# A change to a kernel

A Trainium2 kernel in raw Bass. Each change is traced through the code before it is run; then its result is given, and at the end why.

## The inputs

From the reference program:

~~~python
kernel_name = 'mk_vit_tower_cls_d2_tok_img768_r4_66144b'
~~~

The reference program's inputs, by name, type and shape:

~~~text
x: float32 [32, 3, 64, 64]
cls_tok: float32 [1, 1, 192]
L0_tok_W: float32 [192, 768]
L0_tok_b: float32 [192]
L0_attn_w_qkv: float32 [192, 576]
L0_attn_b_qkv: float32 [576]
L0_attn_w_l: float32 [12, 12]
L0_attn_b_l: float32 [12]
L0_attn_w_w: float32 [12, 12]
L0_attn_b_w: float32 [12]
L0_attn_w_proj: float32 [192, 192]
L0_attn_b_proj: float32 [192]
L0_ffn_norm_scale: float32 [192]
L0_ffn_gate_w: float32 [16, 192]
L0_ffn_gate_b: float32 [16]
L0_ffn_mlp1_w: float32 [16, 768, 192]
L0_ffn_mlp1_b: float32 [16, 768]
L0_ffn_mlp2_w: float32 [16, 192, 384]
L0_ffn_mlp2_b: float32 [16, 192]
L1_attn_Wb: float32 [192, 192]
L1_attn_bb: float32 [192]
L1_attn_Wd: float32 [192, 1]
L1_attn_bd: float32 [1]
L1_attn_Wi: float32 [192, 192]
L1_attn_bi: float32 [192]
L1_attn_gamma: float32 [192]
L1_attn_beta: float32 [192]
L1_ffn_router_w: float32 [192, 8]
L1_ffn_wi: float32 [8, 192, 768]
L1_ffn_wo: float32 [8, 768, 192]
~~~

## The kernel

This version passes the check below. Parts that the changes do not touch are left out, as marked.

~~~python
# ... lines 1 to 3 stand in the diff
F32 = mybir.dt.float32
F32R = mybir.dt.float32r
ALU = mybir.AluOpType
ACT = mybir.ActivationFunctionType
AX_X = mybir.AxisListType.X
IMAGES, PATCHES, DIM = 32, 16, 192
SEQ = PATCHES + 1
TOKENS = IMAGES * SEQ
IMG_TILE = 7
TILE = IMG_TILE * SEQ
NTILES = -(-IMAGES // IMG_TILE)
TILE_IMGS = [min(IMG_TILE, IMAGES - IMG_TILE * i) for i in range(NTILES)]
ROWS = [n * SEQ for n in TILE_IMGS]
HALF = TOKENS // 2
KA, KB = 128, DIM - 128
PIX = 768
PIXC = PIX // 128
HEADS, HDIM = 12, 16
HG = HEADS // 2
HROWS = HG * SEQ
HD = HG * HDIM
E0, F0, TOPK = 16, 384, 4
E1, F1 = 8, 768
C0, C1 = F0 // 128, F1 // 128
W1C = 768
W2C0, W2C1 = C0 * DIM, C1 * DIM
NBLK = DIM // 3
LIMIT = 7.0
# ... lines 32 to 36 left out
def layout(blocks):
    at, out = 0, {}
# ... lines 39 to 51 left out
def build(nc, xp, tokw, rows, pk1, pk2, w0, w1, out):
    ctx = ExitStack()
    with ctx:
        def sb(name, shape, dt=F32, stack=ctx):
            return stack.enter_context(nc.sbuf_tensor(name, shape, dt))
        def sem(name):
            return ctx.enter_context(nc.semaphore(name))
        pk2_sb = sb("pk2_sb", [128, PK2_COLS])
        rows_sb = sb("rows_sb", [16, RW_COLS])
        ident = sb("ident", [128, 128])
# ... lines 62 to 76 left out
        gexp = sb("gexp", [128, NTILES, E0])
        top8 = sb("top8", [128, NTILES, 8])
        above = sb("above", [128, NTILES, E0])
        equal = sb("equal", [128, NTILES, E0])
        same = [sb(f"same{k}", [128, NTILES, E0]) for k in range(2)]
        count = sb("count", [128, NTILES])
        comb = sb("comb", [128, NTILES, E0])
# ... lines 84 to 90 stand in the diff
        xb_hi = sb("xb_hi", [128, TOKENS], F32R)
        xb_hl = sb("xb_hl", [128, TOKENS], F32R)
        raw1 = [sb(f"raw1_{k}", [128, 2 * W1C]) for k in range(2)]
        raw2 = [sb(f"raw2_{k}", [128, W2C1]) for k in range(2)]
        w1_hi = [sb(f"w1_hi{k}", [128, 2 * W1C], F32R) for k in range(2)]
        w1_lo = [sb(f"w1_lo{k}", [128, 2 * W1C], F32R) for k in range(2)]
# ... lines 97 to 133 left out
        prod = sb("prod", [128, 3, 4, IMAGES // 2], stack=scan)
        hz = sb("hz", [128, 3, TOKENS], stack=scan)
        scan.close()
        hid_hi = [sb(f"hid_hi{k}", [128, C1, TOKENS], F32R) for k in range(2)]
        hid_lo = [sb(f"hid_lo{k}", [128, C1, TOKENS], F32R) for k in range(2)]
# ... lines 139 to 147 stand in the diff
            return pk1_sb[0:r, a:a + n]
        def p2(name, r=128):
            a, n = PK2[name]
            return pk2_sb[0:r, a:a + n]
        def rw(name, r=1):
            a, n = RW[name]
            return rows_sb[0:r, a:a + n]
        def tile_cols(i):
            return slice(TILE * i, TILE * i + ROWS[i])
# ... lines 157 to 166 left out
        smax_ready, lg_shift, exp_ready, ssum_ready, srec_ready, prob_ready = (
            sem(n) for n in ("smax_ready", "lg_shift", "exp_ready", "ssum_ready", "srec_ready", "prob_ready"))
        wmix_ready, mix_mm, abd_ready, proj_mm, h1_ready = (
            sem(n) for n in ("wmix_ready", "mix_mm", "abd_ready", "proj_mm", "h1_ready"))
        ssq_ready, rms_sd, rms_rs, t_ready = (sem(n) for n in ("ssq_ready", "rms_sd", "rms_rs", "t_ready"))
        xhi = [sem(f"xhi{k}") for k in range(2)]
        xlo = [sem(f"xlo{k}") for k in range(2)]
        xhl = [sem(f"xhl{k}") for k in range(2)]
# ... lines 175 to 185 stand in the diff
        scan_step = [sem(f"scan_step{k}") for k in range(2)]
        base2_ready, hz_act, hz_dve, ht_mm, ht_ready, h3_ready = (
# ... lines 188 to 208 stand in the diff
        @block.sync
        def _(sp):
            sp.dma_start(tokw_sb[:], tokw.rearrange("p (c d) -> p c d", d=DIM)).then_inc(tokw_in, 16)
            for i in range(NTILES):
                cols = slice(PIXC * TILE * i, PIXC * (TILE * i + ROWS[i]))
                sp.dma_start(xp_sb[:, cols], xp[:, cols]).then_inc(xp_in[i], 16)
            sp.dma_start(pk1_sb[:], pk1).then_inc(pk1_in, 16)
            sp.dma_start(rows_sb[:], rows).then_inc(rows_in, 16)
# ... lines 217 to 222 left out
            def load2(layer, dram, e, k):
                n = layer["W2"]
                sp.dma_start(raw2[k][:, 0:n], dram[bass.ds(e, 1), :, 2 * W1C:2 * W1C + n].rearrange("a p c -> (a p) c"))\
                  .then_inc(layer["s"]["raw2"][k], 16)
            for n, layer in enumerate(LAYERS):
                s = layer["s"]
                for k in range(2):
                    if n:
                        sp.wait_ge(LAYERS[0]["s"]["w1_hi"], 2 * (E0 - 1 + k))
                        sp.wait_ge(LAYERS[0]["s"]["w1_lo"], 2 * (E0 - 1 + k))
# ... lines 233 to 239 stand in the diff
                        sp.wait_ge(s["w1_hi"], 4 * i + 2 * k + 2)
# ... lines 241 to 247 stand in the diff
                sp.dma_start(out[tile_cols(i), :], h[0:ROWS[i], i, :]).then_inc(stored, 16)
            sp.wait_ge(stored, 16 * NTILES)
        @block.scalar
        def _(act):
            act.dma_start(ident[:], pk1[:, 0:128]).then_inc(ident_in, 16)
# ... lines 253 to 270 left out
            def split_w1(layer, e, k, pair, reused):
                s = layer["s"]
                act.wait_ge(s["raw1"][k], 16 * pair + 16)
                if reused:
                    act.wait_ge(s["up"], 6 * e - 6)
                for a in (0, W1C):
                    act.activation(w1_hi[k][:, a:a + W1C], raw1[k][:, a:a + W1C], ACT.Copy).then_inc(s["w1_hi"], 1)
            def split_w2(layer, e, k, pair, reused):
                s = layer["s"]
                act.wait_ge(s["raw2"][k], 16 * pair + 16)
                if reused:
                    act.wait_ge(s["down"], NTILES * e - NTILES)
                act.activation(w2_hi[k][:, 0:layer["W2"]], raw2[k][:, 0:layer["W2"]], ACT.Copy).then_inc(s["w2_hi"], 1)
# ... lines 284 to 298 left out
            def mixed_out(n):
                act.wait_ge(lg_mm, n + 1)
                at = QUARTERS[n]
                act.activation(lg[0:HROWS, at, :], ps[0:HROWS, 4 + at, 0:HALF], ACT.Identity,
                               bias=p1("bl")[0:HROWS, at // 2:at // 2 + 1]).then_inc(lg_ready, 1)
# ... lines 304 to 319 left out
            split_w1(LAYERS[0], 1, 1, 0, False)
            evac_transposed(1, 0)
            act.wait_ge(ssq_ready, 4)
            act.wait_ge(cleared, CLEARED)
            act.activation(roots[:], squares[:], ACT.Sqrt, bias=eps_col).then_inc(rms_sd, 1)
            evac_transposed(2, 0, 128)
            split_x(0, 2)
# ... lines 327 to 372 stand in the diff
                bank, a = 2 * (n // 2) + half, 64 * (n % 2)
                act.wait_ge(wall_mm, bank + 1)
                return act.activation(dst, ps[a:a + 64, bank, 0:HALF], func, bias=p2("ball")[a:a + 64, n:n + 1])
            for c in range(3):
                wall_out(ACT.Identity, bvec[0:64, c, :], c, 0).then_inc(bvec_ready, 1)
# ... lines 378 to 385 left out
            for half in range(2):
                for c in range(2):
                    bank, a, o = 4 + half, 64 * c, 64 * half
                    act.wait_ge(wall_mm, bank + 1)
                    act.activation(rmat[o:o + 64, :, c, 3, :].rearrange("p t b -> p b t"),
                                   ps[a:a + 64, bank, 0:HALF].rearrange(halves, t=SEQ), ACT.Identity,
                                   bias=p2("ball")[a:a + 64, 4 + c:5 + c]).then_inc(inj_ready, 1)
# ... lines 393 to 411 left out
            def period1(p, k, pair, age, has_up, has_next):
                layer, s = LAYERS[1], moe[1]
                for j in range(C1 if has_up else 0):
                    act.wait_ge(s["up"], 6 * p + j + 1)
                    if j == 0 and age > 1:
                        act.wait_ge(s["down"], NTILES * p - NTILES)
                    slot = 2 * (j % 3)
                    act.activation(hid_hi[k][:, j, :].rearrange("p (a b) -> p a b", a=2), ps[:, slot:slot + 2, 0:HALF],
                                   ACT.Relu).then_inc(s["hid_hi"], 1)
                    if age == 0 and j == 2:
                        exps(1, E1)
                if has_next:
                    split_w1(layer, p + 2, k, pair + 1, True)
                if has_up:
                    split_w2(layer, p, k, pair, age > 1)
            periods(act, E1, period1)
        @block.gpsimd
        def _(pool):
# ... lines 430 to 450 left out
            def make_period(layer):
                def period(p, k, pair, age, has_up, has_next):
                    if has_next:
                        low_w1(layer, p + 2, k, pair + 1, True)
                    if has_up:
                        low_w2(layer, p, k, pair, age > 1)
                return period
            pool.wait_ge(pk1_in, 16)
            pool.wait_ge(ln[0]["xn"], NTILES)
            for i, r in enumerate(ROWS):
                pool.tensor_tensor(h[0:r, i, :], h[0:r, i, :], p1("bp", r), ALU.add).then_inc(hb_ready, 1)
            low_w1(LAYERS[0], 0, 0, 0, False)
            low_w1(LAYERS[0], 1, 1, 0, False)
# ... lines 464 to 470 stand in the diff
            for i, r in enumerate(ROWS):
                pool.tensor_tensor(h[0:r, i, :], h[0:r, i, :], xn[0:r, i, :], ALU.add).then_inc(hx_ready, 1)
                pool.wait_ge(hx_ready, NTILES + 2 + i)
                pool.tensor_tensor(h[0:r, i, :], h[0:r, i, :], p2("beta", r), ALU.add).then_inc(base2_ready, 1)
            pool.wait_ge(rot_step, DQ_STEP)
            pool.wait_ge(sin_ready, 2)
            pool.tensor_tensor(wq[:], dq[:], cos_h[:].unsqueeze(1).to_broadcast([128, 3, HALF]), ALU.mult)\
# ... lines 478 to 482 left out
        def _(dve):
# ... lines 484 to 491 left out
            def layer_norm(k, src, ready):
                s = ln[k]
                row_stats(k, src, ready)
                dve.wait_ge(s["sd"], 1)
                dve.reciprocal(rstd[:], sd[:]).then_inc(s["step"], 1)
                dve.wait_ge(s["step"], NTILES + 1)
                for i, r in enumerate(ROWS):
                    dve.tensor_scalar(xn[0:r, i, :], src[0:r, i, :], mv[0:r, i, 0:1], rstd[0:r, i:i + 1], ALU.subtract,
                                      ALU.mult).then_inc(s["xn"], 1)
# ... lines 501 to 510 left out
            def router(k, E, top, on_probs):
# ... lines 512 to 517 left out
                over = [128, NTILES, E]
                key = x if on_probs else g
                bound = top8[:, :, top - 1:top].to_broadcast(over)
                def each(v):
                    return v.unsqueeze(2).to_broadcast(over)
                def normalize(v):
                    step(dve.tensor_reduce(gsum[:], v, AX_X, ALU.add))
                    step(dve.reciprocal(grec[:], gsum[:]))
                def logits():
                    dve.wait_ge(s["mm"], NTILES)
                    bank = ps[:, 6, 0:NTILES * E].rearrange("p (t e) -> p t e", e=E)
                    for tiles, m in ((slice(0, 4), TILE), (slice(4, 5), ROWS[4])):
                        n[0] += 1
                        if k == 0:
                            dve.tensor_tensor(gl[0:m, tiles, 0:E], bank[0:m, tiles, :], p2("gb", m).unsqueeze(1)
                                              .to_broadcast([m, tiles.stop - tiles.start, E]), ALU.add).then_inc(s["step"], 1)
                        else:
                            dve.tensor_copy(gl[0:m, tiles, 0:E], bank[0:m, tiles, :]).then_inc(s["step"], 1)
                    dve.wait_ge(s["step"], n[0])
                    step(dve.tensor_reduce(gmax[:], g, AX_X, ALU.max))
                    dve.tensor_tensor(x, g, each(gmax[:]), ALU.subtract).then_inc(s["shift"], 1)
# ... lines 539 to 552 left out
                def places(d0, d1):
                    d = d0
                    while d < d1:
                        turn = (d.bit_length() - 1) % 2
                        a, b = same[turn], same[1 - turn]
                        dve.tensor_copy(b[:, :, 0:d], a[:, :, 0:d]).then_inc(s["step"], 1)
                        n[0] += 1
                        step(dve.tensor_tensor(b[:, :, d:E], a[:, :, d:E], a[:, :, 0:E - d], ALU.add))
                        d *= 2
                def weights():
# ... lines 563 to 568 left out
                    last = dve.tensor_tensor(c, place, x, ALU.mult)
# ... lines 570 to 659 left out
            for i, r in enumerate(ROWS):
                dve.wait_ge(ln[1]["xn"], i + 1)
                dve.scalar_tensor_tensor(xw[0:r, i, :], xn[0:r, i, :], rroots[0:r, 1, i:i + 1], p2("scale", r), ALU.mult,
                                         ALU.mult)\
                   .then_inc(t_ready, 1)
            b1v = b1x[:].rearrange("p (e j) -> p e j", j=6)
            p2b = p2("b1").rearrange("p (e j) -> p e j", j=6)
            dve.tensor_copy(b1v[:, :, 0:C0], p2b[:, :, 0:C0]).then_inc(b1_ready, 1)
# ... lines 668 to 752 stand in the diff
                n[0] += 1
                ins.then_inc(rot_step, 1)
            def step(ins):
                part(ins)
                dve.wait_ge(rot_step, n[0])
            part(dve.memset(hs[:, :, 3, :], 1.0))
            for c in range(3):
                bank, a = 2 * (c // 2) + 1, 64 * (c % 2)
# ... lines 761 to 833 left out
            for i, r in enumerate(ROWS):
                dve.wait_ge(t_ready, NTILES + i + 1)
                dve.scalar_tensor_tensor(h[0:r, i, :], xw[0:r, i, :], rstd[0:r, i:i + 1], h[0:r, i, :], ALU.mult, ALU.add)\
                   .then_inc(h3_ready, 1)
# ... lines 838 to 843 stand in the diff
                for j in range(C1):
                    if has_up:
                        dve.wait_ge(s["hid_hi"], C1 * p + j + 1)
                        if j == 0 and age > 1:
                            dve.wait_ge(s["down"], NTILES * p - NTILES)
                        slot = 2 * (j % 3)
                        dve.scalar_tensor_tensor(hid_lo[k][:, j, :].rearrange("p (a b) -> p a b", a=2),
                                                 ps[:, slot:slot + 2, 0:HALF], 0.0,
                                                 hid_hi[k][:, j, :].bitcast(F32).rearrange("p (a b) -> p a b", a=2),
                                                 ALU.max, ALU.subtract).then_inc(s["hid_lo"], 1)
                        if age == 0 and j == 1:
                            logits()
                        elif age == 0 and j == 3:
                            probs()
                        elif age == 0 and j == 5:
                            largest()
                        elif age == 1 and j == 2:
                            places(1, E1)
                        elif age == 1 and j == 5:
                            weights()
                            dve.wait_ge(rt[1]["comb"], 1)
                if age:
                    for i in range(NTILES):
                        add_expert(s, p, k, i, age)
            periods(dve, E1, period1)
        @block.tensor
        def _(pe):
            def transposes(k, src, ready, b0, twice):
                for i, r in enumerate(ROWS):
# ... lines 873 to 876 left out
                    ins = pe.transpose(ps[0:KB, b, c:c + r], src[0:r, i, 128:DIM], ident[0:r, 0:r])
                    if twice:
                        ins = pe.matmul(ps[KB:128, b, c:c + r], src[0:r, i, 128:DIM], ident[0:r, 0:r], start=True,
# ... lines 880 to 884 left out
            def group(dst, pairs):
                for n, (a, b) in enumerate(pairs):
                    ins = pe.matmul(dst, a, b, start=(n == 0), stop=(n == len(pairs) - 1), skip_group_check=True)
                return ins
# ... lines 889 to 953 left out
            def attend(i):
                r = ROWS[i]
                pe.wait_ge(abd_ready, i + 1)
                for q in range(HEADS // 2):
                    at = 32 * (q % 4)
                    b, c = (q // 4, 128 * i) if i < 4 else (2, 128 * (q // 4))
                    ins = group(ps[at:at + 32, b, c:c + r],
# ... lines 961 to 968 left out
            for i, r in enumerate(ROWS):
                group(ps[0:r, 3 + i, 0:DIM], [
                    (xt[0:KA, 0, tile_cols(i)], p1("wp_a")),
                    (xt[0:KB, 1, tile_cols(i)], p1("wp_b", KB))]).then_inc(proj_mm, 1)
            transposes(2, xw, lambda i: pe.wait_ge(t_ready, i + 1), 0, True)
            xt_ready(2)
            pe.wait_ge(pk2_in, 16)
            pe.wait_ge(h1_ready, NTILES)
            for i, r in enumerate(ROWS):
# ... lines 978 to 1005 stand in the diff
                                            stop=(n == len(parts) - 1), skip_group_check=True)
                    ins.then_inc(s["up"], 1)
            def down(layer, p, k, age, has_up):
                s, C, b = layer["s"], layer["C"], 1 - k
                pe.wait_ge(s["hid_lo"], C * p)
                pe.wait_ge(s["w2_hi"], p)
# ... lines 1012 to 1021 stand in the diff
                    for c in range(C):
                        w = slice(c * DIM, (c + 1) * DIM)
                        pairs += [(hid_hi[b][:, c, tile_cols(i)], w2_hi[b][:, w]), (hid_hi[b][:, c, tile_cols(i)], w2_lo[b][:, w]),
                                  (hid_lo[b][:, c, tile_cols(i)], w2_hi[b][:, w])]
                    group(ps[0:r, DOWN_BANKS[i], 0:DIM], pairs).then_inc(s["down"], 1)
# ... lines 1027 to 1058 stand in the diff
                for hh in range(2):
                    w = slice(2 * n * NBLK, min(2 * n + 2, 7) * NBLK)
                    at = ps[0:128, 2 * n + hh, 0:HALF] if n < 3 else ps[hh * 64:(hh + 1) * 64, 6, 0:HALF]
                    group(at, [(p2(name, kk)[:, w], xt[0:kk, kc, hh * HALF:(hh + 1) * HALF])
                               for kc, (name, kk) in enumerate((("wall_a", KA), ("wall_b", KB)))]).then_inc(wall_mm, 1)
            pe.wait_ge(hz_act, 3)
            pe.wait_ge(hz_dve, 3)
            pe.wait_ge(hx_ready, NTILES + 1)
            pe.wait_ge(inj_ready, 5)
            for i, r in enumerate(ROWS):
                a, b = tile_cols(i).start, tile_cols(i).stop
                for c in range(3):
                    at = ps[0:r, i, c * NBLK:(c + 1) * NBLK]
                    if b <= HALF:
                        ins = pe.transpose(at, hz[0:64, c, a:b], ident[0:64, 0:64])
                    elif a >= HALF:
                        ins = pe.transpose(at, hz[64:128, c, a:b], ident[64:128, 64:128])
                    else:
                        ins = pe.matmul(at, hz[:, c, a:b], p2("sel"), start=True, stop=True, skip_group_check=True)
                ins.then_inc(ht_mm, 1)
            transposes(4, xn, lambda i: pe.wait_ge(ln[4]["xn"], i + 1), 5, True)
            xt_ready(4)
            for i, r in enumerate(ROWS):
                group(ps[0:r, 6, i * E1:(i + 1) * E1], [
# ... lines 1083 to 1089 stand in the diff
        second = np.zeros((128, w.shape[1]), w.dtype)
        second[0:KB] = w[KA:DIM]
        return w[0:KA], second
    def every_row(v):
        return np.broadcast_to(v[None], (128, DIM))
    def pack(where, cols, parts, n=128):
        out = np.zeros((n, cols), np.float32)
        for name, (at, width) in where.items():
# ... lines 1098 to 1101 left out
    cols = np.zeros((PIX, IMAGES, SEQ), x.dtype)
    cols[:, :, 1:] = x
    cols = cols.reshape(PIXC, 128, TOKENS).transpose(1, 0, 2)
# ... lines 1105 to 1117 left out
    at = np.arange(HROWS)
# ... lines 1119 to 1141 left out
    def expert_blocks(first, second):
        E, C = first.shape[0], second.shape[1] // 128
        tail = first[:, KA:DIM]
# ... lines 1145 to 1164 left out
~~~

## The check

Each version is built for the chip and then run in the instruction-level simulator with its race detector on. The run must end, and the outputs must be finite and agree with the reference within bounds. A version can fail by a data race, a semaphore race, a deadlock, NaN or inf, wrong values, a read of memory that it has not written, or a refusal by the build. The simulator fills memory that was never written with NaN and refuses most reads of bytes that still belong to an earlier tile. The race detector takes semaphore waits and drains, with what follows from them, as order. Queue order serves between TensorE's matmuls and transposes, except in the row-tile case below; on another engine it does not order a compute instruction's write after an earlier compute instruction's read, whatever the distance. It also counts as data races, when nothing orders them, two engines on one PSUM bank and 32-partition quadrant, reads included; two matmuls from different row tiles of one tiling mode into one bank and quadrant; and two Pool instructions in which different Q7 cores both read or both write the same 16 partitions, the cores being counted from each operand's start partition. A wait on an engine's compute instruction covers its earlier compute instructions. Most reads of SBUF or PSUM bytes last written under another tensor's name are refused, padding included.

## Change 1, to the kernel above

~~~diff
--- before.py
+++ after.py
@@ -1,3 +1,4 @@
+import math
 from contextlib import ExitStack
 import concourse.bass as bass
 from concourse import mybir
@@ -84,7 +85,7 @@
         eps_t = sb("eps_t", [128, 1])
         hpi_t = sb("hpi_t", [128, 1])
         eps_col, half_pi_col = eps_t[:, 0:1], hpi_t[:, 0:1]
-        comb_t = sb("comb_t", [16, NTILES, 128])
+        comb_t = sb("comb_t", [16, TOKENS])
         b1x = sb("b1x", [128, E0 * 6])
         xa_hi = sb("xa_hi", [128, TOKENS], F32R)
         xa_lo = sb("xa_lo", [128, TOKENS], F32R)
@@ -139,9 +140,10 @@
         w2_hi = [sb(f"w2_hi{k}", [128, W2C1], F32R) for k in range(2)]
         w2_lo = [sb(f"w2_lo{k}", [128, W2C1], F32R) for k in range(2)]
         lin = sb("lin", [128, C0, TOKENS])
-        glu = sb("glu", [128, C0, TOKENS])
         gact = sb("gact", [128, C0, TOKENS])
-        aval = sb("aval", [128, C0, TOKENS])
+        comb_bc = sb("comb_bc", [128, E0, TOKENS])
+        acc = sb("acc", [128, 2, TOKENS])
+        comb_dram = nc.dram_tensor("comb_dram", (E0, TOKENS), F32).ap()
         ps = ctx.enter_context(nc.psum_tensor("ps", [128, 8, 512], F32))
         def p1(name, r=128):
             a, n = PK1[name]
@@ -175,11 +177,14 @@
         rt = [dict(mm=sem(f"rt{k}_mm"), step=sem(f"rt{k}_step"), shift=sem(f"rt{k}_shift"), exp=sem(f"rt{k}_exp"),
                    comb=sem(f"rt{k}_comb")) for k in range(2)]
         b1_ready, hx_ready, hb_ready, bw_in = (sem(n) for n in ("b1_ready", "hx_ready", "hb_ready", "bw_in"))
-        ct_mm, ct_ready, b2_mm, base_ready = (sem(n) for n in ("ct_mm", "ct_ready", "b2_mm", "base_ready"))
+        ct_mm, ct_ready, acc_ready, ot_mm, h2_ready = (sem(n) for n in ("ct_mm", "ct_ready", "acc_ready", "ot_mm", "h2_ready"))
+        comb_out = sem("comb_out")
+        comb_in = [sem(f"comb_in{k}") for k in range(3)]
         moe = [dict(raw1=[sem(f"m{k}_raw1_{j}") for j in range(2)], raw2=[sem(f"m{k}_raw2_{j}") for j in range(2)],
-                    **{n: sem(f"m{k}_{n}") for n in ("w1_hi", "w1_lo", "w2_hi", "w2_lo", "up", "glu", "lin", "clamp",
-                                                     "gact", "aval", "hid_hi", "hid_lo", "down", "y")})
-               for k in range(2)]
+                    **{n: sem(f"m{k}_{n}") for n in names})
+               for k, names in enumerate((
+                   ("w1_hi", "w1_lo", "w2_hi", "w2_lo", "up", "gact", "lin", "scaled", "clamp", "aval", "hid_hi", "hid_lo", "down"),
+                   ("w1_hi", "w1_lo", "w2_hi", "w2_lo", "up", "hid_hi", "hid_lo", "down", "y")))]
         wall_mm, bvec_ready, dec_ready, inj_ready = (sem(n) for n in ("wall_mm", "bvec_ready", "dec_ready", "inj_ready"))
         nsq_ready, norm_ready, ang_ready, sin_ready, rot_step, wq_ready = (
             sem(n) for n in ("nsq_ready", "norm_ready", "ang_ready", "sin_ready", "rot_step", "wq_ready"))
@@ -188,21 +193,24 @@
             sem(n) for n in ("base2_ready", "hz_act", "hz_dve", "ht_mm", "ht_ready", "h3_ready"))
         stored = sem("stored")
         DOWN_BANKS = (0, 1, 2, 6, 7)
-        BIAS_BANKS = (5, 3, 4, 5, 3)
+        ACC_BANKS = (0, 1, 2, 3)
+        OUT_BANKS = (4, 5, 6, 7, 0)
         QUARTERS = (0, 2, 1, 3)
         CLEARED = 7
+        COMB_SLOT = 4
+        GATE_MAX = LIMIT / (1.0 + math.exp(-1.702 * LIMIT))
         DQ_STEP = 15
         LAYERS = [
             dict(E=E0, C=C0, W2=W2C0, dram=w0, s=moe[0]),
             dict(E=E1, C=C1, W2=W2C1, dram=w1, s=moe[1]),
         ]
-        def periods(eng, n_experts, period):
+        def periods(eng, n_experts, period, ahead=2):
             period(0, 0, 0, 0, True, True)
             period(1, 1, 0, 1, True, True)
             with eng.Fori(0, n_experts // 2 - 2) as i:
                 period(2 * i + 2, 0, i + 1, 2, True, True)
                 period(2 * i + 3, 1, i + 1, 2, True, True)
-            period(n_experts - 2, 0, n_experts // 2 - 1, 2, True, False)
+            period(n_experts - 2, 0, n_experts // 2 - 1, 2, True, ahead == 1)
             period(n_experts - 1, 1, n_experts // 2 - 1, 2, True, False)
             period(n_experts, 0, n_experts // 2, 2, False, False)
         block = ctx.enter_context(nc.Block())
@@ -233,7 +241,7 @@
                     load1(layer, layer["dram"], k, k)
                     if n:
                         sp.wait_ge(LAYERS[0]["s"]["w2_hi"], E0 - 1 + k)
-                        sp.wait_ge(LAYERS[0]["s"]["w2_lo"], E0 - 1 + k)
+                        sp.wait_ge(LAYERS[0]["s"]["w2_lo"], 2 * (E0 - 1 + k))
                     load2(layer, layer["dram"], k, k)
                 with sp.Fori(0, layer["E"] // 2 - 1) as i:
                     for k in range(2):
@@ -241,7 +249,7 @@
                         sp.wait_ge(s["w1_lo"], 4 * i + 2 * k + 2)
                         load1(layer, layer["dram"], 2 * i + 2 + k, k)
                         sp.wait_ge(s["w2_hi"], 2 * i + k + 1)
-                        sp.wait_ge(s["w2_lo"], 2 * i + k + 1)
+                        sp.wait_ge(s["w2_lo"], (2 - n) * (2 * i + k + 1))
                         load2(layer, layer["dram"], 2 * i + 2 + k, k)
             for i in range(NTILES):
                 sp.wait_ge(moe[1]["y"], NTILES * (E1 - 1) + i + 1)
@@ -327,46 +335,73 @@
             def exps(k, E):
                 act.wait_ge(rt[k]["shift"], 1)
                 act.activation(gexp[:, :, 0:E], gexp[:, :, 0:E], ACT.Exp).then_inc(rt[k]["exp"], 1)
+            def combine_out():
+                act.wait_ge(ct_mm, NTILES)
+                act.activation(comb_t[:, 0:4 * TILE].rearrange("p (t c) -> p t c", t=4),
+                               ps[0:E0, 0, :].rearrange("p (t c) -> p t c", t=4)[:, :, 0:TILE], ACT.Copy).then_inc(ct_ready, 1)
+                act.activation(comb_t[:, 4 * TILE:TOKENS], ps[0:E0, 1, 0:ROWS[4]], ACT.Copy).then_inc(ct_ready, 1)
+                act.wait_ge(ct_ready, 2)
+                act.dma_start(comb_dram[:, :], comb_t[:]).then_inc(comb_out, 16)
+                act.wait_ge(comb_out, 16)
+                for e in range(E0):
+                    act.dma_start(comb_bc[:, e, :], comb_dram[e:e + 1, :].partition_broadcast(128)).then_inc(comb_in[min(e, 2)], 16)
             def period0(p, k, pair, age, has_up, has_next):
                 layer, s = LAYERS[0], moe[0]
-                def linear(j):
-                    act.wait_ge(s["up"], 6 * p + 2 * j + 2)
+                def gated(c):
+                    act.wait_ge(s["up"], 6 * p + 2 * c + 1)
                     if age:
-                        act.wait_ge(s["aval"], C0 * p - C0 + j + 1)
-                    slot = 2 * ((2 * j + 1) % 3)
-                    act.activation(lin[:, j, :].rearrange("p (a b) -> p a b", a=2), ps[:, slot:slot + 2, 0:HALF],
-                                   ACT.Identity, bias=b1x[:, bass.ds(6 * p + 3 + j, 1)]).then_inc(s["lin"], 1)
-                def gated(j):
-                    act.wait_ge(s["glu"], C0 * p + j + 1)
-                    if age:
-                        act.wait_ge(s["aval"], C0 * p - C0 + j + 1)
-                    act.activation(gact[:, j, :], glu[:, j, :], ACT.Gelu_apprx_sigmoid).then_inc(s["gact"], 1)
-                def high(j, e, b):
-                    act.wait_ge(s["aval"], C0 * e + j + 1)
-                    if age > 1 and j == 0:
-                        act.wait_ge(s["down"], NTILES * p - NTILES)
-                    act.activation(hid_hi[b][:, j, :], aval[:, j, :], ACT.Copy).then_inc(s["hid_hi"], 1)
+                        act.wait_ge(s["aval"], C0 * p - C0 + c + 1)
+                    act.activation(gact[:, c, :].rearrange("p (a b) -> p a b", a=2), ps[:, 4:6, 0:HALF],
+                                   ACT.Gelu_apprx_sigmoid, bias=b1x[:, bass.ds(6 * p + c, 1)]).then_inc(s["gact"], 1)
+                def linear(c, e, old):
+                    act.wait_ge(s["up"], 6 * e + 2 * c + 2)
+                    if old:
+                        act.wait_ge(s["hid_lo"], C0 * e - C0 + c + 1)
+                    act.activation(lin[:, c, :].rearrange("p (a b) -> p a b", a=2), ps[:, 6:8, 0:HALF],
+                                   ACT.Identity, bias=b1x[:, bass.ds(6 * e + 3 + c, 1)]).then_inc(s["lin"], 1)
+                def high(c, e, old):
+                    act.wait_ge(s["aval"], C0 * e + c + 1)
+                    if old:
+                        act.wait_ge(s["down"], 6 * e - 6 + 2 * c + 2)
+                    act.activation(hid_hi[0][:, c, :], lin[:, c, :], ACT.Copy).then_inc(s["hid_hi"], 1)
+                def split_w1_half(a):
+                    act.wait_ge(s["raw1"][1 - k], 16 * (pair + k) + 16)
+                    act.wait_ge(s["up"], 6 * p)
+                    act.activation(w1_hi[1 - k][:, a:a + W1C], raw1[1 - k][:, a:a + W1C], ACT.Copy).then_inc(s["w1_hi"], 1)
+                def split_w2_whole():
+                    act.wait_ge(s["raw2"][k], 16 * pair + 16)
+                    if age > 1:
+                        act.wait_ge(s["down"], 6 * p - 6)
+                    act.activation(w2_hi[k][:].rearrange("p (c d) -> p c d", c=C0)[:, :, 0:DIM],
+                                   raw2[k][:, 0:W2C0].rearrange("p (c d) -> p c d", d=DIM), ACT.Copy).then_inc(s["w2_hi"], 1)
+                if age:
+                    linear(2, p - 1, age > 1)
+                    high(1, p - 1, age > 1)
                 if has_up:
-                    linear(0)
                     gated(0)
-                    linear(1)
-                    high(0, p, k)
+                    if age and has_next:
+                        split_w1_half(0)
+                    linear(0, p, age > 0)
+                if age:
+                    high(2, p - 1, age > 1)
+                if has_up:
                     gated(1)
-                    linear(2)
-                    gated(2)
-                    high(1, p, k)
-                if has_next:
-                    split_w1(layer, p + 2, k, pair + 1, True)
-                if not has_up:
-                    act.wait_ge(ct_mm, NTILES)
-                    act.activation(comb_t[:, 0:4, 0:TILE], ps[0:E0, 3, :].rearrange("p (t c) -> p t c", t=4)[:, :, 0:TILE],
-                                   ACT.Copy).then_inc(ct_ready, 1)
-                    act.activation(comb_t[:, 4, 0:ROWS[4]], ps[0:E0, 4, 0:ROWS[4]], ACT.Copy).then_inc(ct_ready, 1)
-                if has_up:
-                    split_w2(layer, p, k, pair, age > 1)
-                    high(2, p, k)
+                    if age and has_next:
+                        split_w1_half(W1C)
+                    linear(1, p, age > 0)
+                    if age == 0:
+                        gated(2)
+                        split_w2_whole()
+                        combine_out()
+                        high(0, p, age > 0)
+                    else:
+                        high(0, p, age > 0)
+                        gated(2)
+                        split_w2_whole()
             exps(0, E0)
-            periods(act, E0, period0)
+            periods(act, E0, period0, 1)
+            act.wait_ge(moe[0]["down"], 6 * E0)
+            act.activation(acc[:, 0, :].rearrange("p (a b) -> p a b", a=2), ps[:, 0:2, 0:HALF], ACT.Copy).then_inc(acc_ready, 1)
             root(2)
             evac_transposed(3, 5)
             def wall_out(func, dst, n, half):
@@ -464,7 +499,6 @@
             pool.wait_ge(ln[1]["xn"], NTILES)
             for i, r in enumerate(ROWS):
                 pool.tensor_tensor(h[0:r, i, :], h[0:r, i, :], xn[0:r, i, :], ALU.add).then_inc(hx_ready, 1)
-            periods(pool, E0, make_period(LAYERS[0]))
             pool.wait_ge(tr[3]["mm"], NTILES)
             pool.memset(hz[:], 0.0).then_inc(hx_ready, 1)
             pool.wait_ge(ln[2]["xn"], NTILES)
@@ -668,85 +702,86 @@
             dve.tensor_scalar(b1v[:, :, C0:6], p2b[:, :, C0:6], 1.0, None, ALU.add).then_inc(b1_ready, 1)
             evac_transposed(2, 0, 128)
             split_x(0)
-            def add_expert(s, p, k, i, age):
-                r = ROWS[i]
-                dve.wait_ge(s["down"], NTILES * p - NTILES + i + 1)
-                if age > 1 or i:
-                    dve.wait_ge(s["y"], NTILES * p - NTILES + i)
-                dve.scalar_tensor_tensor(h[0:r, i, :], ps[0:r, DOWN_BANKS[i], 0:DIM], comb[0:r, i, bass.ds(p - 1, 1)],
-                                         h[0:r, i, :], ALU.mult, ALU.add).then_inc(s["y"], 1)
-            def bias_rows():
-                dve.wait_ge(moe[0]["y"], NTILES * (E0 - 1))
-                for i, r in enumerate(ROWS):
-                    dve.wait_ge(b2_mm, i + 1)
-                    dve.tensor_tensor(h[0:r, i, :], ps[0:r, BIAS_BANKS[i], 0:DIM], h[0:r, i, :], ALU.add)\
-                       .then_inc(base_ready, 1)
-                dve.wait_ge(base_ready, NTILES)
             logits, probs, largest, places, weights = router(0, E0, TOPK, False)
             def period0(p, k, pair, age, has_up, has_next):
                 s = moe[0]
-                def gate(j):
-                    dve.wait_ge(s["up"], 6 * p + 2 * j + 1)
-                    if age:
-                        dve.wait_ge(s["gact"], C0 * p - C0 + j + 1)
-                    slot = 2 * ((2 * j) % 3)
-                    dve.tensor_scalar(glu[:, j, :].rearrange("p (a b) -> p a b", a=2), ps[:, slot:slot + 2, 0:HALF],
-                                      b1x[:, bass.ds(6 * p + j, 1)], LIMIT, ALU.add, ALU.min).then_inc(s["glu"], 1)
-                def clamp(j):
-                    dve.wait_ge(s["lin"], C0 * p + j + 1)
-                    dve.tensor_scalar(lin[:, j, :], lin[:, j, :], 1.0 + LIMIT, 1.0 - LIMIT, ALU.min, ALU.max)\
+                def scaled(c, e):
+                    dve.wait_ge(s["gact"], C0 * e + c + 1)
+                    dve.scalar_tensor_tensor(gact[:, c, :], gact[:, c, :], GATE_MAX, comb_bc[:, bass.ds(e, 1), :]
+                                             .rearrange("p a t -> p (a t)"), ALU.min, ALU.mult).then_inc(s["scaled"], 1)
+                def clamp(c, e):
+                    dve.wait_ge(s["lin"], C0 * e + c + 1)
+                    dve.tensor_scalar(lin[:, c, :], lin[:, c, :], 1.0 + LIMIT, 1.0 - LIMIT, ALU.min, ALU.max)\
                        .then_inc(s["clamp"], 1)
-                def value(j):
-                    dve.wait_ge(s["clamp"], C0 * p + j + 1)
-                    dve.wait_ge(s["gact"], C0 * p + j + 1)
-                    if age:
-                        dve.wait_ge(s["hid_lo"], C0 * p - C0 + j + 1)
-                    dve.tensor_tensor(aval[:, j, :], gact[:, j, :], lin[:, j, :], ALU.mult).then_inc(s["aval"], 1)
-                def low(j, e, b):
-                    dve.wait_ge(s["hid_hi"], C0 * e + j + 1)
-                    if age > 1 and j == 0:
-                        dve.wait_ge(s["down"], NTILES * p - NTILES)
-                    dve.tensor_tensor(hid_lo[b][:, j, :], aval[:, j, :], hid_hi[b][:, j, :].bitcast(F32), ALU.subtract)\
+                def value(c, e):
+                    dve.wait_ge(s["scaled"], C0 * e + c + 1)
+                    dve.wait_ge(s["clamp"], C0 * e + c + 1)
+                    dve.tensor_tensor(lin[:, c, :], gact[:, c, :], lin[:, c, :], ALU.mult).then_inc(s["aval"], 1)
+                def low(c, e, old):
+                    dve.wait_ge(s["hid_hi"], C0 * e + c + 1)
+                    if old:
+                        dve.wait_ge(s["down"], 6 * e - 6 + 2 * c + 2)
+                    dve.tensor_tensor(hid_lo[0][:, c, :], lin[:, c, :], hid_hi[0][:, c, :].bitcast(F32), ALU.subtract)\
                        .then_inc(s["hid_lo"], 1)
-                def add(i):
-                    if age == 1:
-                        dve.wait_ge(hx_ready, i + 1)
-                    if age:
-                        add_expert(s, p, k, i, age)
+                def low_w1_half(n):
+                    a = n * W1C
+                    dve.wait_ge(s["up"], 6 * p)
+                    dve.wait_ge(s["w1_hi"], 2 * p + 2 + n + 1)
+                    dve.tensor_tensor(w1_lo[1 - k][:, a:a + W1C], raw1[1 - k][:, a:a + W1C],
+                                      w1_hi[1 - k][:, a:a + W1C].bitcast(F32), ALU.subtract).then_inc(s["w1_lo"], 1)
+                def low_w2_whole():
+                    parts = w2_hi[1 - k][:].rearrange("p (c d) -> p c d", c=C0)
+                    raw = raw2[1 - k][:, 0:W2C0].rearrange("p (c d) -> p c d", d=DIM)
+                    if age > 2:
+                        dve.wait_ge(s["down"], 6 * p - 12)
+                    dve.wait_ge(s["w2_hi"], p)
+                    dve.tensor_tensor(parts[:, :, DIM:256], raw[:, :, KA:DIM], parts[:, :, KA:DIM].bitcast(F32), ALU.subtract)\
+                       .then_inc(s["w2_lo"], 1)
+                    dve.tensor_tensor(parts[:, :, 256:384], raw[:, :, 0:KA], parts[:, :, 0:KA].bitcast(F32), ALU.subtract)\
+                       .then_inc(s["w2_lo"], 1)
                 if age:
-                    low(2, p - 1, 1 - k)
-                if has_up:
-                    gate(0)
-                    clamp(0)
-                    gate(1)
-                    value(0)
-                    clamp(1)
-                    if age == 1:
-                        places(1, E0)
-                    gate(2)
-                    low(0, p, k)
-                    value(1)
-                if not has_up:
-                    bias_rows()
-                if age == 1:
+                    low_w2_whole()
+                    scaled(2, p - 1)
+                    clamp(2, p - 1)
+                    value(2, p - 1)
+                    low(1, p - 1, age > 1)
+                if age == 0:
+                    places(1, E0)
                     weights()
                     dve.wait_ge(rt[0]["comb"], 1)
-                add(0)
+                    dve.wait_ge(comb_in[0], 16)
+                if age == 1 and has_up:
+                    dve.wait_ge(comb_in[1], 16)
+                if age > 1 and has_up:
+                    dve.wait_ge(comb_in[2], 16 * (E0 - 2))
                 if has_up:
-                    clamp(2)
-                add(1)
+                    scaled(0, p)
+                    if age and has_next:
+                        low_w1_half(0)
+                    clamp(0, p)
+                    value(0, p)
+                if age:
+                    low(2, p - 1, age > 1)
                 if has_up:
-                    low(1, p, k)
-                add(2)
-                if has_up:
-                    value(2)
-                add(3)
-                add(4)
+                    scaled(1, p)
+                    if age and has_next:
+                        low_w1_half(1)
+                    clamp(1, p)
+                    value(1, p)
+                    low(0, p, age > 0)
             logits()
             largest()
             dve.wait_ge(b1_ready, 2)
-            periods(dve, E0, period0)
-            layer_norm(2, h, lambda i: dve.wait_ge(moe[0]["y"], NTILES * (E0 - 1) + i + 1))
+            periods(dve, E0, period0, 1)
+            dve.wait_ge(moe[0]["down"], 6 * E0)
+            dve.tensor_copy(acc[:, 1, :].rearrange("p (a b) -> p a b", a=2), ps[:, 2:4, 0:HALF]).then_inc(acc_ready, 1)
+            def combined(i):
+                r = ROWS[i]
+                dve.wait_ge(ot_mm, i + 1)
+                dve.wait_ge(hx_ready, i + 1)
+                dve.tensor_tensor(h[0:r, i, :], ps[0:r, OUT_BANKS[i], 0:DIM], h[0:r, i, :], ALU.add).then_inc(h2_ready, 1)
+                dve.wait_ge(h2_ready, i + 1)
+            layer_norm(2, h, combined)
             evac_transposed(3, 5)
             n = [0]
             def part(ins):
@@ -838,6 +873,13 @@
             layer_norm(4, h, lambda i: dve.wait_ge(h3_ready, i + 1))
             evac_transposed(4, 5, 128)
             split_x(1)
+            def add_expert(s, p, k, i, age):
+                r = ROWS[i]
+                dve.wait_ge(s["down"], NTILES * p - NTILES + i + 1)
+                if age > 1 or i:
+                    dve.wait_ge(s["y"], NTILES * p - NTILES + i)
+                dve.scalar_tensor_tensor(h[0:r, i, :], ps[0:r, DOWN_BANKS[i], 0:DIM], comb[0:r, i, bass.ds(p - 1, 1)],
+                                         h[0:r, i, :], ALU.mult, ALU.add).then_inc(s["y"], 1)
             logits, probs, largest, places, weights = router(1, E1, 1, True)
             def period1(p, k, pair, age, has_up, has_next):
                 s = moe[1]
@@ -978,28 +1020,67 @@
                 group(ps[0:r, 6, i * E0:(i + 1) * E0], [
                     (xt[0:KA, 0, tile_cols(i)], p2("gate_a")),
                     (xt[0:KB, 1, tile_cols(i)], p2("gate_b", KB))]).then_inc(rt[0]["mm"], 1)
+            def products(hi, lo, col):
+                a, b = slice(col, col + 128), slice(W1C + col, W1C + col + 128)
+                return [(hi[:, a], xa_hi), (hi[:, b], xb_hl), (hi[:, a], xa_lo), (lo[:, a], xa_hi), (lo[:, b], xb_hl)]
+            def up0(p, k, j, age):
+                s = moe[0]
+                if age or j > 1:
+                    pe.wait_ge(s["lin" if j % 2 else "gact"], C0 * p + j // 2)
+                col = (j // 2 + C0 * (j % 2)) * 128
+                parts = products(w1_hi[k], w1_lo[k], col)
+                for n, (w, x) in enumerate(parts):
+                    for hh in range(2):
+                        ins = pe.matmul(ps[:, 4 + 2 * (j % 2) + hh, 0:HALF], w, x[:, hh * HALF:(hh + 1) * HALF], start=(n == 0),
+                                        stop=(n == len(parts) - 1), skip_group_check=True)
+                ins.then_inc(s["up"], 1)
+            def down0(e, k, j, first, last):
+                s, c, hh = moe[0], j // 2, j % 2
+                cols = slice(hh * HALF, (hh + 1) * HALF)
+                w = w2_hi[k][:, c * 2 * DIM:(c + 1) * 2 * DIM]
+                main, tail, low = w[:, 0:128], w[:, 128:256], w[:, 256:384]
+                begin, end = first and c == 0, last and c == C0 - 1
+                hi, lo = hid_hi[0][:, c, cols], hid_lo[0][:, c, cols]
+                pe.wait_ge(s["hid_hi"], C0 * e + c + 1)
+                pe.matmul(ps[:, ACC_BANKS[hh], 0:HALF], main, hi, start=begin, stop=False, skip_group_check=True)
+                pe.wait_ge(s["w2_lo"], 2 * e + 2)
+                pe.matmul(ps[:, ACC_BANKS[hh], 0:HALF], low, hi, start=False, stop=False, skip_group_check=True)
+                pe.matmul(ps[:, ACC_BANKS[2 + hh], 0:HALF], tail, hi, start=begin, stop=False, skip_group_check=True)
+                pe.wait_ge(s["hid_lo"], C0 * e + c + 1)
+                pe.matmul(ps[:, ACC_BANKS[hh], 0:HALF], main, lo, start=False, stop=end, skip_group_check=True)
+                pe.matmul(ps[:, ACC_BANKS[2 + hh], 0:HALF], tail, lo, start=False, stop=end, skip_group_check=True)\
+                  .then_inc(s["down"], 1)
+            def combine_rows():
+                pe.wait_ge(rt[0]["comb"], 1)
+                for i, r in enumerate(ROWS):
+                    b, c = (0, 128 * i) if i < 4 else (1, 0)
+                    pe.transpose(ps[0:E0, b, c:c + r], comb[0:r, i, :], ident[0:r, 0:r]).then_inc(ct_mm, 1)
+            def period0(p, k, pair, age, has_up, has_next):
+                s = moe[0]
+                if has_up:
+                    pe.wait_ge(s["w1_hi"], 2 * p + 2)
+                    pe.wait_ge(s["w1_lo"], 2 * p + 2)
+                if age == 1:
+                    pe.wait_ge(ct_ready, 2)
+                for j in range(6):
+                    if has_up:
+                        up0(p, k, j, age)
+                    if age:
+                        down0(p - 1, 1 - k, j, age == 1, not has_up)
+                    if age == 0 and j == COMB_SLOT:
+                        combine_rows()
             def up(layer, p, k, age):
                 s = layer["s"]
                 pe.wait_ge(s["w1_hi"], 2 * p + 2)
                 pe.wait_ge(s["w1_lo"], 2 * p + 2)
-                hi, lo, first = w1_hi[k], w1_lo[k], age == 0
+                first = age == 0
                 for j in range(6):
                     if age > 1 and j < 2:
                         pe.wait_ge(s["y"], NTILES * p - 2 * NTILES + 2 + j)
-                    if layer is LAYERS[0]:
-                        col = (j // 2 + C0 * (j % 2)) * 128
-                        if j in (1, 3, 5) and not (first and j < 3):
-                            pe.wait_ge(s["glu"], C0 * p + (0, 1, 2)[j // 2])
-                        elif j in (0, 2, 4) and not (first and j < 3):
-                            pe.wait_ge(s["lin"], C0 * p + (-1, 0, 1)[j // 2])
-                    else:
-                        col = j * 128
-                        if not (first and j < 3):
-                            pe.wait_ge(s["hid_lo"], C1 * p + j - 2)
+                    if not (first and j < 3):
+                        pe.wait_ge(s["hid_lo"], C1 * p + j - 2)
                     slot = 2 * (j % 3)
-                    a, b = slice(col, col + 128), slice(W1C + col, W1C + col + 128)
-                    parts = [(hi[:, a], xa_hi[:]), (hi[:, b], xb_hl[:]), (hi[:, a], xa_lo[:]), (lo[:, a], xa_hi[:]),
-                             (lo[0:KB, b], xb_hl[0:KB, :])]
+                    parts = products(w1_hi[k], w1_lo[k], j * 128)
                     for n, (w, x) in enumerate(parts):
                         for hh in range(2):
                             ins = pe.matmul(ps[:, slot + hh, 0:HALF], w, x[:, hh * HALF:(hh + 1) * HALF], start=(n == 0),
@@ -1012,10 +1093,7 @@
                 pe.wait_ge(s["w2_lo"], p)
                 for i, r in enumerate(ROWS):
                     if i in (0, 2) and has_up:
-                        if layer is LAYERS[0]:
-                            pe.wait_ge(s["glu" if i else "lin"], C0 * p + (C0 if i else 2))
-                        else:
-                            pe.wait_ge(s["hid_lo"], C1 * p + (5 if i else 4))
+                        pe.wait_ge(s["hid_lo"], C1 * p + (5 if i else 4))
                     elif age > 1 and (i > 2 or not has_up):
                         pe.wait_ge(s["y"], NTILES * p - 2 * NTILES + i + 1)
                     pairs = []
@@ -1027,32 +1105,22 @@
             def x_split(k):
                 pe.wait_ge(xhi[k], 3)
                 pe.wait_ge(xlo[k], 2)
-            def make_period(layer, routing, last_work):
-                def period(p, k, pair, age, has_up, has_next):
-                    if has_up:
-                        up(layer, p, k, age)
-                    else:
-                        last_work()
-                    if age == 1:
-                        pe.wait_ge(routing["shift"], 1)
-                    if age:
-                        down(layer, p, k, age, has_up)
-                return period
-            def bias_rows():
-                pe.wait_ge(rt[0]["comb"], 1)
-                pe.wait_ge(moe[0]["glu"], C0 * E0)
-                pe.wait_ge(moe[0]["lin"], C0 * E0)
-                for i, r in enumerate(ROWS):
-                    b, c = (3, 128 * i) if i < 4 else (4, 0)
-                    pe.transpose(ps[0:E0, b, c:c + r], comb[0:r, i, :], ident[0:r, 0:r]).then_inc(ct_mm, 1)
-                pe.wait_ge(ct_ready, 2)
-                for i, r in enumerate(ROWS):
-                    if i >= 3:
-                        pe.wait_ge(base_ready, i - 2)
-                    pe.matmul(ps[0:r, BIAS_BANKS[i], 0:DIM], comb_t[:, i, 0:r], rw("b2", E0), start=True, stop=True)\
-                      .then_inc(b2_mm, 1)
+            def period1(p, k, pair, age, has_up, has_next):
+                if has_up:
+                    up(LAYERS[1], p, k, age)
+                if age == 1:
+                    pe.wait_ge(rt[1]["shift"], 1)
+                if age:
+                    down(LAYERS[1], p, k, age, has_up)
             x_split(0)
-            periods(pe, E0, make_period(LAYERS[0], rt[0], bias_rows))
+            periods(pe, E0, period0, 1)
+            pe.wait_ge(acc_ready, 2)
+            for i, r in enumerate(ROWS):
+                at = ps[0:r, OUT_BANKS[i], :]
+                pe.matmul(at[:, 0:DIM], comb_t[:, tile_cols(i)], rw("b2", E0), start=True, stop=False, skip_group_check=True)
+                pe.matmul(at[:, 0:KA], acc[:, 0, tile_cols(i)], ident[:], start=False, stop=False, skip_group_check=True)
+                pe.matmul(at[:, KA:DIM], acc[:, 1, tile_cols(i)], p2("sel"), start=False, stop=True, skip_group_check=True)\
+                  .then_inc(ot_mm, 1)
             transposes(3, xn, lambda i: pe.wait_ge(ln[2]["xn"], i + 1), 5, False)
             xt_ready(3)
             for n in range(4):
@@ -1083,7 +1151,7 @@
                     (xt[0:KA, 0, tile_cols(i)], p2("rout_a")),
                     (xt[0:KB, 1, tile_cols(i)], p2("rout_b", KB))]).then_inc(rt[1]["mm"], 1)
             x_split(1)
-            periods(pe, E1, make_period(LAYERS[1], rt[1], lambda: None))
+            periods(pe, E1, period1)
 def lay_out(a):
     import numpy as np
     def ab(w):
~~~

### Trace

1. Hunks in order.
   - `import math` is added.
   - `comb_t` becomes [16, TOKENS].
   - `glu` and `aval` go; `comb_bc`, `acc` and DRAM `comb_dram` arrive.
   - Semaphores: `acc_ready`, `ot_mm`, `h2_ready`, `comb_out`, `comb_in[0..2]`; layer 0 gains `scaled` and loses `glu` and `y`.
   - Constants: `ACC_BANKS` 0-3, `OUT_BANKS` 4,5,6,7,0, `COMB_SLOT`, `GATE_MAX`; `periods` gets `ahead`.
   - SP: `w2_lo` counts double for layer 0.
   - ACT: new `combine_out` and `period0`, then a copy of banks 0-1 to `acc`.
   - Pool: the layer 0 periods leave.
   - DVE: new `period0`, low splits, copy of banks 2-3, `combined`.
   - PE: `up0` in banks 4-7, `down0` in banks 0-3, `combine_rows`, a final three-matmul group, and `period1` in place of `make_period`.

2. Space. `comb_bc` is 16*544*4 = 34816 B and `acc` 4352 B. `glu` and `aval` release 13056 B, and `comb_t` falls by 384 B. Net growth is 25728 B per partition. Several allocations are left out, so the total cannot be formed.

3. Does moving the clamp after Gelu change values? Before: `min(x+b, 7)`, then the activation. Now: the activation, then `min(.., GATE_MAX)` with 7/(1+exp(-11.914)). x*sigmoid(1.702x) rises for positive x and is at most 0 for negative x, so the two agree. Multiplying by `comb` before the linear W2 product is equivalent to scaling the expert afterwards. Equal up to rounding.

4. W2 layout. `w2_hi[k]` has 1152 columns, three blocks of 384. ACT fills 0:192. DVE fills 192:256 with the tail residue and 256:384 with the main residue. In `down0`, `main` and `low` go to bank hh, and `tail` (64 high columns, 64 low) goes to bank 2+hh. The final matmul uses `p2("sel")`, the 128-row operand that the straddling `hz` tile already uses to merge two 64-row halves into 64 columns. `acc[:, 0]` goes through `ident` to columns 0:128, and `acc[:, 1]` to 128:192. The arithmetic holds.

5. `comb_t` indexing. Transposes put tile i at bank 0 column 128*i for i < 4, and tile 4 in bank 1. The copy takes 119 columns each into 119*i, and 68 into 476:544. The total is 544. ACT waits for `ct_ready` 2 before the DMA and for `comb_out` 16 before the broadcasts. `comb_in[2]` receives 14*16 and is awaited at 16*(E0-2) = 224, its full total. No partial count is used, as the Trainium skill asks for DMA semaphores (DMA: Bandwidth & Descriptors).

6. Counts of `down`: six per expert. Chunk c of expert e waits `6*e - 6 + 2*c + 2`, which covers both halves of chunk c of expert e-1. For e = 1, c = 0 this is 2. The final value 6*16 = 96 matches the wait `6 * E0`. SP's `w2_lo` wait for layer 1 is 2*(15+k), and DVE issues two per expert, so k = 1 needs 32. That is reached in period 16, where `low_w2_whole` runs under `age`.

7. W1 splits. At period p = 1, `split_w1_half` fills buffer 1-k = 0 for expert 2, waiting `up` 6, which is the end of expert 0. `w1_hi` then holds 4 from the prologue, and DVE's first half waits 2*1+2+0+1 = 5. Correct. With `ahead == 1`, period 14 prepares expert 15; period 15 prepares none. Total is 32.

8. Does period 0 deadlock? PE j = 0..3 needs `gact` 1 and `lin` 1 at j = 2 and 3, which ACT gives from `up` 1 and 2. At j = 4 it needs `gact` 2, given after `up` 3. Then `combine_rows` waits `comb`, which DVE produces after `places` and `weights`. ACT reaches `gated(2)` after `up` 5, which PE has issued before `combine_rows`. PE's j = 5 needs `lin` 2, given after `up` 4. ACT then waits `ct_mm`, served by PE. No cycle.

9. Banks at the start of layer 0. The router writes `group(ps[0:r, 6, i * E0:(i + 1) * E0], ...)` with `rt[0]["mm"]`. DVE reads it in `logits()`: `bank = ps[:, 6, 0:NTILES * E]`, two `tensor_tensor` instructions, after `dve.wait_ge(s["mm"], NTILES)`. Question: what keeps the first user of bank 6 behind that read?
   - The old `up` at age 0 used slots 2*(j%3), banks 0-5. Bank 6 was first written by `down`, behind `if age == 1: pe.wait_ge(routing["shift"], 1)`. The new layer 0 period drops that wait.
   - The new `up0` writes `ps[:, 4 + 2 * (j % 2) + hh, 0:HALF]`. At p = 0, j = 1 it writes banks 6 and 7, columns 0:272, on all partitions. The router logits sit at bank 6, columns 0:80, so the bytes themselves overlap.
   - Its guard is `if age or j > 1`, false for age 0, j = 1. There is no wait inside.

10. Could an earlier PE wait cover the read? Between router and j = 1 stand `x_split(0)` (`xhi` 3, `xlo` 2), `w1_hi` 2 and `w1_lo` 2.
   - DVE's `split_x(0)` is written before `logits()`, so its increments say nothing about later instructions. ACT's `split_x(0, 2)` also precedes `exps(0, E0)`, the first ACT item that waits `shift`.
   - `w1_hi` 2 comes from ACT's prologue, and `w1_lo` 2 from Pool's early `low_w1(LAYERS[0], 0, ...)`. Neither depends on the router.
   - The first PE wait downstream of `logits()` is `comb` in `combine_rows`, after j = 4. The j = 2 wait on `gact` 1 follows `exps` on ACT and so the shift, yet that too comes after j = 1.
   - Nothing orders the matmuls of j = 1 after DVE's read of bank 6. The Trainium skill (PSUM page) requires a TensorE write and a VectorE read of one bank and quadrant to be kept apart by a semaphore, whatever the addresses.

11. Remaining places. `combine_rows` writes banks 0 and 1 before the first `down0`, which waits `ct_ready` 2. `OUT_BANKS` 4-7 follow `acc_ready` 2, and both final copies stand after the last `gact` and `lin` reads. Whether Pool's `low_w1` writes rows 64:128 of the second half, which `lo[:, b]` now reads whole, lies in left-out lines. These add no firmer finding.

12. Weighing. The bank 6 conflict is unordered on every schedule and is met in the first period of layer 0. If the overwrite lands early, it would also spoil the routing, but the detector should report the missing order first. The forecast is a data race between `up0` at p = 0, j = 1 and the read in `logits()`.

Verdict before the run: it fails with a data race (chance of passing: 6 in 100).

### Result

The version failed with a data race.

~~~text
PsumBankConflict: PSUM bank conflict (core 0): DVE READ(ps) and the earlier PE WRITE(ps) both use PSUM bank 6, partitions 0-31, and nothing orders them: the earlier instruction is PE instruction #265 and engine DVE is only synchronized with PE instructions through #248.
Prior Instruction I-2540 :  PE Matmult out=[dt.float32@ps_set+3072:[[4096, 128], [1, 272]]] in=[dt.float32r@xa_hi_set:[[544, 128], [1, 272]], dt.float32r@w1_lo0_set+384:[[1536, 128], [1, 128]]] start_tensor_calc=False stop_tensor_calc=False tile_size=(128, 128) tile_position=(0, 0) 
Current Instruction I-1207 : DVE TensorTensor wait:S[rt0_mm]>=5 out=[dt.float32@gl_set:[[80, 119], [1, 64]]] in=[dt.float32@ps_set+3072:[[4096, 119], [1, 64]], dt.float32@pk2_sb_set+224:[[1703, 119], [0, 4], [1, 16]]] op=AluOpType.add  update:S[rt0_step]++1
~~~

## Trying a fix

Steps 9 and 10 found it: PE #265, I-2540, is `up0`'s write at p = 0, j = 1; I-1207 is the first `logits()` read, synchronized through #248 only. PE needs `shift` 1. `down0` likewise reads `main` before any wait covering ACT's `split_w2_whole`; `w2_hi` e + 1 supplies it.

~~~diff
--- before.py
+++ after.py
@@ -1043,4 +1043,5 @@
                 hi, lo = hid_hi[0][:, c, cols], hid_lo[0][:, c, cols]
                 pe.wait_ge(s["hid_hi"], C0 * e + c + 1)
+                pe.wait_ge(s["w2_hi"], e + 1)
                 pe.matmul(ps[:, ACC_BANKS[hh], 0:HALF], main, hi, start=begin, stop=False, skip_group_check=True)
                 pe.wait_ge(s["w2_lo"], 2 * e + 2)
@@ -1114,4 +1115,5 @@
                     down(LAYERS[1], p, k, age, has_up)
             x_split(0)
+            pe.wait_ge(rt[0]["shift"], 1)
             periods(pe, E0, period0, 1)
             pe.wait_ge(acc_ready, 2)
~~~

`shift` follows both `logits()` reads on DVE and needs only router matmuls already issued. From expert 1, `high(0)` precedes `split_w2_whole` on ACT, so `hid_hi` did not cover the weights; `w2_hi` reaches e + 1 without needing that `down0`, so neither wait should deadlock. The main remaining risk is Pool's left-out `low_w1`: rows 64:128 may be unwritten, or the space may not suffice. A pass is more likely than not. Chance of passing: 72 in 100.

The patched version passed the check.

The pass confirms that `shift` closes the bank 6 race in the simulator; the patched version was not run on a chip. The patch cures the fault but orders more than needed: `up0` at j = 0 writes only banks 4 and 5, yet now waits too, giving up that overlap. No run tested the `w2_hi` wait alone. The try's "before any wait" is false for expert 0, where `split_w2_whole()` precedes `high(0, ...)`. The forecast's doubt about `low_w1` rested on left-out lines.

## Why change 1 failed

The rule comes from the checker text: accesses by TensorE and VectorE to one PSUM bank and 32-partition quadrant must be ordered by semaphore waits or drains, directly or through other engines. The Trainium skill's PSUM page agrees and settles the chip: a TensorE write and a VectorE read on one bank and quadrant at the same time raise a collision. Columns 0 to 79 also overlap, so logits could be overwritten.

Before the change, layer 0 first wrote bank 6 in `down`, behind `pe.wait_ge(routing["shift"], 1)`, and its age 0 `up` kept to banks 0 to 5.

The trace in hindsight. The forecast was right. Steps 9 and 10 decided it. Step 10 has one false phrase: "The first PE wait downstream of `logits()` is `comb` in `combine_rows`". The first is `gact` >= 1 at j = 2, since `exps` waits `shift` before `gated(0)`; the step's own later sentence says so, and j = 1 stays unguarded. The result settles the doubt in step 10 about the earlier waits: DVE and the matmul are unordered. Step 11's doubt about rows 64:128 rested on left-out lines, and the patched version passes with `lo[:, b]` read whole. The trace missed a second gap, which no run showed by itself: for experts after the first, `down0` at j = 0 starts with a matmul on `w2_hi` whose `hid_hi` wait ACT meets in `high(0, ...)`, before `split_w2_whole()`. The later chunks are covered by the `w2_lo` wait already passed at j = 0.

To carry over. When a change reassigns PSUM banks or drops a wait at a phase boundary, list for each bank and quadrant the last accesses of the previous phase, reads and writes alike, and find the wait, direct or through other engines, that puts another engine's first new access behind them. Look most closely where the guard is skipped on the first trip.
